# A change to a kernel

A Trainium2 kernel in raw Bass. Each change is traced through the code before it is run; then its result is given, and at the end why.

## The inputs

The reference program's inputs, by name, type and shape:

~~~text
x: float32 [50000, 128]
src: int32 [25000]
dst: int32 [25000]
L0_gnn_W1: float32 [128, 256]
L0_gnn_b1: float32 [256]
L0_gnn_W2: float32 [256, 128]
L0_gnn_b2: float32 [128]
L1_gnn_W_msg: float32 [128, 128]
L1_gnn_b_msg: float32 [128]
L1_gnn_W_att: float32 [256, 1]
L1_gnn_b_att: float32 [1]
L1_gnn_W_ih: float32 [384, 128]
L1_gnn_b_ih: float32 [384]
L1_gnn_W_hh: float32 [384, 128]
L1_gnn_b_hh: float32 [384]
L1_gnn_gamma: float32 [128]
L1_gnn_beta: float32 [128]
~~~

## The kernel

This version passes the check below. Parts that the changes do not touch are left out, as marked.

~~~python
from contextlib import ExitStack
import concourse.bass as bass
import numpy as np
from concourse import mybir
N = 50000
E = 25000
D = 128
P = 128
J = 4
GN = J * P
NG = -(-N // GN)
NP = NG * GN
NT = NG * J
TAIL = N - (NG - 1) * GN
U = 4
KEPT = 54
FREE = NG - KEPT
HS = 7
HU = 2 * HS
ET = -(-E // P)
EP = ET * P
EL = EP + P
QC = 4
QT = NT // QC
DM = D + 2
PAD_DST = 65535
SKIP = 1 << 20
SURE = 1e30
LN_EPS = 1e-5
BN_EPS = 1e-5
ALU = mybir.AluOpType
ACT = mybir.ActivationFunctionType
AX_X = mybir.AxisListType.X
F32 = mybir.dt.float32
I32 = mybir.dt.int32
F16 = mybir.dt.float16
BF16 = mybir.dt.bfloat16
class Group:
    def __init__(self, i, c, kept=None, unroll=U):
        self.i, self.c, self.unroll = i, c, unroll
        self.index = i * unroll + c
        self.fixed = isinstance(i, int)
        self.kept = self.index >= FREE if self.fixed else kept
    def slot(self, k):
        return self.c % k
    def done(self):
        return self.i * self.unroll + (self.c + 1)
    def freed(self, k):
        return self.i * self.unroll + (self.c + 1 - k)
    def pairs(self):
        return self.i * (self.unroll // 2) + (self.c + 1) // 2
    def dma(self, k, n=1):
        return self.i * (16 * n * (self.unroll // k)) + 16 * n * (self.c // k + 1)
    def dma_freed(self, k, n=1):
        return self.i * (16 * n * (self.unroll // k)) + 16 * n * (self.c // k)
def groups_of_slot(u, k):
    return len(range(u, NG, k))
def wait_all_dmas(eng, slots, n=1, groups=NG):
    for u, sem in enumerate(slots):
        eng.wait_ge(sem, 16 * n * len(range(u, groups, len(slots))))
def wait(eng, sem, value):
    if isinstance(value, int) and value <= 0:
        return
    eng.wait_ge(sem, value)
def in_register(eng, value):
    return value if isinstance(value, int) else eng.to_reg(value)
def run_pass(eng, step, lag, kept_only=False, unroll=U):
    def at(i, u, kept=None):
        def group_of(stage_lag):
            g = Group(i, u - stage_lag, kept, unroll)
            return None if g.fixed and not (FREE if kept_only else 0) <= g.index < NG else g
        return group_of
    first, border, last = -(-(lag + unroll) // unroll), FREE // unroll, NG // unroll
    if not kept_only:
        for t in range(first * unroll):
            step(at(t // unroll, t % unroll))
        with eng.Fori(first, border) as i:
            for u in range(unroll):
                step(at(i, u, False))
    for t in range(border * unroll, (border + first) * unroll):
        step(at(t // unroll, t % unroll))
    with eng.Fori(border + first, last) as i:
        for u in range(unroll):
            step(at(i, u, True))
    for t in range(last * unroll, NG + lag):
        step(at(t // unroll, t % unroll))
def build_gnn(nc, x, src, dst, w1, b1, w2, b2, wmsg, bmsg, watt, batt, wih, bih, whh, bhh, gamma, beta, out):
    ctx = ExitStack()
    with ctx:
        def sb(name, shape, dt=F32):
            return ctx.enter_context(nc.sbuf_tensor(name, shape, dt))
        def sem(name):
            return ctx.enter_context(nc.semaphore(name))
        def sems(name, k):
            return [sem(f"{name}{u}") for u in range(k)]
        XP = nc.dram_tensor("XP", [NG, P, J * D], F32).ap()
        G2 = nc.dram_tensor("G2", [NG, P, J * D], F32).ap()
        MT = nc.dram_tensor("MT", [NG, P, J * DM], F32).ap()
        SUM = nc.dram_tensor("SUM", [NG, P, J * D], F32).ap()
        SUMM = nc.dram_tensor("SUMM", [NG, P, J * DM], F32).ap()
        OWN = nc.dram_tensor("OWN", [NG, P, J * D], F32).ap()
        YT = nc.dram_tensor("YT", [NG, P, GN], F32).ap()
        HT = nc.dram_tensor("HT", [NG, P, GN], F32).ap()
        AD = nc.dram_tensor("AD", [NG, P, J], F32).ap()
        xp_rows = XP.rearrange("g p (j d) -> (g p j) d", d=D)
        g2_rows = G2.rearrange("g p (j d) -> (g p j) d", d=D)
        mt_rows = MT.rearrange("g p (j d) -> (g p j) d", d=DM)
        sum_rows = SUM.rearrange("g p (j d) -> (g p j) d", d=D)
        summ_rows = SUMM.rearrange("g p (j d) -> (g p j) d", d=DM)
        def group_of_table(table, g):
            return table[bass.ds(g.index, 1)].rearrange("a p n -> (a p) n")
        bank = [ctx.enter_context(nc.psum_tensor(f"bank{b}", [P, 512], F32)) for b in range(8)]
        bank_r, bank_n = (bank[2], bank[6]), (bank[5], bank[7])
        ident = sb("ident", [P, P])
        ones = sb("ones", [P, P])
        before = sb("before", [P, P])
        after = sb("after", [P, P])
        col_n = sb("col_n", [P, P])
        part_n = sb("part_n", [P, 1])
        tile_h = sb("tile_h", [P, NT], F16)
        tile_base = sb("tile_base", [P, NT])
        sum_row = sb("sum_row", [P, NT])
        w1_sb = sb("w1_sb", [P, 2 * P])
        w2_sb = sb("w2_sb", [P, 2, D])
        wm_sb = sb("wm_sb", [P, DM])
        wih_sb = sb("wih_sb", [P, 3 * D])
        whh_sb = sb("whh_sb", [P, 3 * D])
        b1_sb = sb("b1_sb", [P, 2])
        bih_sb = sb("bih_sb", [P, 3])
        bhh_sb = sb("bhh_sb", [P, 3])
        brz_sb = sb("brz_sb", [P, 2])
        gb_sb = sb("gb_sb", [P, 2])
        batt_sb = sb("batt_sb", [P, 1])
        b2_row = sb("b2_row", [P, D])
        bm_row = sb("bm_row", [P, DM])
        eps_sb = sb("eps_sb", [P, 2])
        ROWI = sb("ROWI", [P, NT], I32)
        LOC = sb("LOC", [P, NT])
        DINV = sb("DINV", [P, NT])
        slow = sb("slow", [P, 1])
        fast = sb("fast", [P, 1])
        slow_i = sb("slow_i", [P, 1], I32)
        def several(name, n, shape, dt=F32):
            return [sb(f"{name}{u}", shape, dt) for u in range(n)]
        zeros = sb("zeros", [P, J * DM])
        e_src = sb("e_src", [P, ET], I32)
        e_dst = sb("e_dst", [P, ET], I32)
# ... lines 148 to 161 left out
        def two(name, shape, dt=F32):
            return [sb(f"{name}{u}", shape, dt) for u in range(2)]
        rowi = several("rowi", 2, [P, 2 * J], I32)
        scl = several("scl", 4, [P, J])
# ... lines 166 to 173 left out
        st_d = several("st_d", 4, [P, J])
        st_v = several("st_v", 4, [P, J])
        st_q = several("st_q", 4, [P, J])
        st_r = several("st_r", 4, [P, J])
        st_m = several("st_m", 4, [P, J])
        p_s = several("p_s", 4, [P, 2 * J])
        p_d = several("p_d", 4, [P, 2 * J])
        p_v = several("p_v", 4, [P, 2 * J])
        p_q = several("p_q", 4, [P, 2 * J])
        p_r = several("p_r", 4, [P, 2 * J])
        p_m = several("p_m", 4, [P, 2 * J])
        hsum = sb("hsum", [P, NG])
        hsq = sb("hsq", [P, NG])
        bn = sb("bn", [P, 8])
        gath = several("gath", 4, [P, J, DM])
        pst6 = [tile[:].rearrange("p j d -> p (j d)")[:, 0:2 * J * 6].rearrange("p (j s) -> p j s", s=6) for tile in gath]
        onehot = several("onehot", 2, [P, J, P])
        keep = sb("keep", [P, KEPT * GN])
        def kept(g, at=0, n=GN):
            return keep[:, bass.ds((g.index - FREE) * GN + at, n)]
        first_steps = ExitStack()
        def early(name, shape, dt=F32):
            return first_steps.enter_context(nc.sbuf_tensor(name, shape, dt))
        dst_e = early("dst_e", [P, ET], I32)
        src_e = early("src_e", [P, ET], I32)
        hi_i = early("hi_i", [P, ET], I32)
        lo_i = early("lo_i", [P, ET], I32)
        hi_f = early("hi_f", [P, ET])
        lo_f = early("lo_f", [P, ET])
        oh_hi = early("oh_hi", [P, HS, NT], BF16)
        oh_lo = early("oh_lo", [P, HS, P], BF16)
        cnt = early("cnt", [P, NT])
        deg = early("deg", [P, NT])
        root = early("root", [P, NT])
        t_a = early("t_a", [P, NT])
        t_b = early("t_b", [P, NT])
        tile_cnt = early("tile_cnt", [P, QC])
        start_i = early("start_i", [P, QC], I32)
        win_src = early("win_src", [P, QC, P], I32)
        win_dst = early("win_dst", [P, QC, P], I32)
        win_t = early("win_t", [P, QC, P], I32)
        win_u = early("win_u", [P, QC, P], I32)
        win_sf = early("win_sf", [P, QC, P])
        win_df = early("win_df", [P, QC, P])
        held = early("held", [P, 1])
        first_steps.close()
        pages = several("page", 28, [P, J * DM])[::-1]
        def names(*counts):
            left = iter(pages)
            return [[next(left)[:, 0:GN] for _ in range(n)] for n in counts]
        s_x, s_o = names(4, 4)
        a_x, a_xb, a_v, a_s, a_T, a_h0, a_h1, a_g, a_r = names(4, 4, 2, 2, 2, 2, 2, 4, 4)
        n_r, n_z, n_y, n_T = names(4, 4, 4, 4)
        n_m = pages[16:20]
        c_y, c_ad, c_h, c_a, c_r, c_z, c_u, c_n, c_t, c_d, c_e, c_sq, c_junk = names(4, 4, 4, 2, 2, 2, 2, 2, 1, 1, 2, 1, 1)
        o_h, o_y, o_t, o_o = names(4, 4, 4, 4)
        loaded = sem("loaded")
        w_loaded = sem("w_loaded")
        consts = sem("consts")
        zeroed = sem("zeroed")
        oh_ready = sem("oh_ready")
        oh_used = sem("oh_used")
        deg_plus = sem("deg_plus")
        rooted = sem("rooted")
        cnt_copied = sem("cnt_copied")
        tile_cnts = sem("tile_cnts")
        tile_cnts_sb = sem("tile_cnts_sb")
        starts = sem("starts")
        starts_sb = sem("starts_sb")
        windows = sem("windows")
        windows_f = sem("windows_f")
        windows_T = sem("windows_T")
        held_rows = sem("held_rows")
# ... lines 247 to 250 left out
        def gathered(n, g):
            return g.dma(4, J) + 16 * J * n * groups_of_slot(g.slot(4), 4)
        block = ctx.enter_context(nc.Block())
        gen = {k: sem("q_" + k) for k in "clear idx colT rows rows2 msg same prod att attd new out place total".split()}
# ... lines 255 to 269 left out
        W_LOADS = 15
        CONSTS = 9
        CLEARS = 1
        def general_clear(sp, n, table, width):
            flag = sp.value_load(slow_i[0:1, 0:1], min_val=0, max_val=1)
            with sp.If(flag > 0):
                with sp.Fori(0, NG) as g:
                    sp.dma_start(table[bass.ds(g, 1)].rearrange("a p n -> (a p) n"), zeros[:, 0:J * width])\
                      .then_inc(gen["clear"], 16)
        def general_pool(pool, n, rows, sums, width):
            q = gen
            flag = pool.value_load(slow_i[0:1, 0:1], min_val=0, max_val=1)
            with pool.If(flag > 0):
                pool.wait_ge(q["clear"], 16 * NG * (n + 1))
                last_row = pool.to_reg(NP - 1)
                with pool.Fori(0, ET) as t:
# ... lines 286 to 288 left out
                    pool.indirect_dma_start(e_msg[:, 0:width], None, rows, bass.IndirectOffsetOnAxis(ap=one_src[:, 0:1], axis=0),
                                            bounds_check=last_row, oob_is_err=False).then_inc(q["rows"], 16)
                    pool.indirect_dma_start(e_sum[:, 0:width], None, sums, bass.IndirectOffsetOnAxis(ap=one_tab[:, 0:1], axis=0),
                                            bounds_check=last_row, oob_is_err=False).then_inc(q["rows2"], 16)
                    if n == 2:
                        pool.indirect_dma_start(e_tgt[:, 0:width], None, rows, bass.IndirectOffsetOnAxis(ap=one_tab[:, 0:1], axis=0),
                                                bounds_check=last_row, oob_is_err=False).then_inc(q["attd"], 16)
                    pool.wait_ge(ready, 1)
                    pool.wait_ge(q["new"], tiles)
                    pool.indirect_dma_start(sums, bass.IndirectOffsetOnAxis(ap=one_out[:, 0:1], axis=0), e_new[:, 0:width], None,
                                            bounds_check=last_row, oob_is_err=False).then_inc(q["out"], 16)
                pool.wait_ge(q["out"], 16 * ET * (n + 1))
        def general_act(act, n):
            flag = act.value_load(slow_i[0:1, 0:1], min_val=0, max_val=1)
            with act.If(flag > 0):
                q = gen
                with act.Fori(0, ET) as t:
                    act.wait_ge(q["msg"], t + 1)
                    nc.scalar.activation(e_att[:, 1:2], e_att[:, 0:1], ACT.Sigmoid, bias=batt_sb[:, 0:1]).then_inc(q["att"], 1)
        def general_tensor(pe, n, width):
            flag = pe.value_load(slow_i[0:1, 0:1], min_val=0, max_val=1)
            q = gen
            with pe.If(flag > 0):
                with pe.Fori(0, ET) as t:
                    pe.wait_ge(q["idx"], t + (n * ET + 1))
                    nc.tensor.transpose(bank[5][:, 0:P], e_col[:], ident[:]).then_inc(q["colT"], 1)
                    pe.wait_ge(q["same"], t + (n * ET + 1))
                    nc.tensor.matmul(bank[6][:, 0:width], e_same[:], e_msg[:, 0:width], start=True, stop=True).then_inc(q["prod"], 1)
        def general_vector(dve, n, width, link):
            flag = dve.value_load(slow_i[0:1, 0:1], min_val=0, max_val=1)
            q = gen
            with dve.If(flag > 0):
                with dve.Fori(0, ET) as t:
                    nc.vector.tensor_copy(one_src[:], e_src[:, bass.ds(t, 1)])
                    nc.vector.tensor_copy(one_tab[:], e_dst[:, bass.ds(t, 1)])
                    nc.vector.tensor_copy(one_f[:, 0:1], e_dstf[:, bass.ds(t, 1)])
                    nc.vector.tensor_scalar(e_col[:], ones[:], e_dstf[:, bass.ds(t, 1)], None, ALU.mult).then_inc(q["idx"], 1)
                    dve.wait_ge(q["colT"], t + (n * ET + 1))
                    dve.wait_ge(q["idx"], t + (n * ET + 1))
                    nc.vector.tensor_scalar(e_same[:], bank[5][:, 0:P], one_f[:, 0:1], None, ALU.is_equal).then_inc(q["place"], 1)
                    dve.wait_ge(q["place"], t * 3 + (3 * n * ET + 1))
                    nc.vector.tensor_tensor_reduce(e_junk[:], e_same[:], after[:], 1.0, 0.0, ALU.mult, ALU.add, one_f[:, 1:2])\
# ... lines 331 to 336 left out
                    if n == 2:
# ... lines 338 to 340 left out
                        dve.wait_ge(q["att"], t + 1)
                        nc.vector.tensor_scalar(e_msg[:, 0:width], e_msg[:, 0:width], e_att[:, 1:2], None, ALU.mult).then_inc(q["same"], 1)
                    else:
                        dve.wait_ge(q["place"], t * 3 + (3 * n * ET + 3))
                        nc.vector.tensor_copy(one_f[:, 1:2], one_f[:, 0:1]).then_inc(q["same"], 1)
                    dve.wait_ge(q["prod"], t + (n * ET + 1))
                    nc.vector.tensor_tensor(e_new[:, 0:width], e_sum[:, 0:width], bank[6][:, 0:width], ALU.add).then_inc(q["total"], 1)
                    dve.wait_ge(q["total"], t + (n * ET + 1))
                    if n == 2:
# ... lines 350 to 354 left out
        def _(sp):
# ... lines 356 to 369 left out
            with sp.Fori(0, KEPT) as i:
                sp.dma_start(keep[:, bass.ds(i * GN, GN)], x[bass.ds(i + FREE, 1)].rearrange("a p n -> (a p) n")).then_inc(kept_in, 16)
            def scale(group_of):
                if (g := group_of(0)) and not g.kept:
                    k = g.slot(4)
                    wait(sp, s_done, g.freed(4))
                    sp.dma_start(s_x[k], group_of_table(x, g)).then_inc(s_in[k], 16)
                if g := group_of(3):
                    k = g.slot(4)
                    done, half = in_register(sp, g.done()), in_register(sp, g.done() - FREE)
                    wait(sp, s_done, done)
                    if g.kept:
                        wait(sp, s_half, half)
                    sp.dma_start(group_of_table(XP, g), s_o[k]).then_inc(s_st[k], 16)
# ... lines 384 to 387 left out
            def conv(group_of):
                if (g := group_of(0)) and not g.kept:
                    k = g.slot(4)
                    wait(sp, a_xbs, g.freed(4))
                    sp.dma_start(a_x[k], group_of_table(x, g)).then_inc(a_in[k], 16)
                if g := group_of(6):
                    k = g.slot(4)
                    wait(sp, a_gs, g.done())
                    sp.dma_start(group_of_table(G2, g), a_g[k]).then_inc(a_st[k], 16)
                    wait(sp, a_rs, g.done())
                    sp.dma_start(group_of_table(OWN, g), a_r[k]).then_inc(a_st[k], 16)
# ... lines 399 to 417 left out
            def gru(group_of):
                if g := group_of(0):
                    k = g.slot(4)
                    wait(sp, c_las, g.freed(4))
                    sp.dma_start(c_ad[k], AD[bass.ds(g.index, 1)].rearrange("a p j -> a (p j)").to_broadcast([P, GN]))\
                      .then_inc(c_ina[k], 16)
                if g := group_of(2):
                    k = g.slot(4)
                    wait(sp, c_ds, g.freed(4))
                    wait(sp, c_pz, g.freed(4))
                    sp.dma_start(c_y[k], group_of_table(YT, g)).then_inc(c_iny[k], 16)
                if (g := group_of(7)) and not g.kept:
                    k = g.slot(4)
                    wait(sp, c_hh, g.done())
                    sp.dma_start(group_of_table(HT, g), c_h[k]).then_inc(c_st[k], 16)
            run_pass(sp, gru, 7)
            wait_all_dmas(sp, c_st, 1, FREE)
            sp.wait_ge(c_sqs, NG)
            def final(group_of):
                if g := group_of(0):
                    k = g.slot(4)
                    wait(sp, o_tr, g.freed(4))
                    if not g.kept:
                        wait(sp, o_q, g.freed(4))
                        sp.dma_start(o_h[k], group_of_table(HT, g)).then_inc(o_inh[k], 16)
                    sp.dma_start(o_y[k], group_of_table(YT, g)).then_inc(o_iny[k], 16)
                if g := group_of(9):
                    k = g.slot(4)
                    wait(sp, o_oo, g.done())
                    sp.dma_start(group_of_table(out, g), o_o[k]).then_inc(o_st[k], 16)
            run_pass(sp, final, 9, unroll=8)
            wait_all_dmas(sp, o_st)
        @block.gpsimd
        def _(pool):
            exact = dict(allow_small_or_imprecise_dtypes=True)
            nc.gpsimd.iota(tile_h[:], [[1, NT]], base=0, channel_multiplier=0, **exact).then_inc(consts, 1)
            nc.gpsimd.iota(col_n[:], [[1, P]], base=0, channel_multiplier=0, **exact).then_inc(consts, 1)
            nc.gpsimd.iota(part_n[:], [[0, 1]], base=0, channel_multiplier=1, **exact).then_inc(consts, 1)
            nc.gpsimd.iota(tile_base[:], [[P, NT]], base=0, channel_multiplier=0, **exact).then_inc(consts, 1)
            nc.gpsimd.iota(sum_row[:], [[GN, NG], [1, J]], base=0, channel_multiplier=J, **exact).then_inc(consts, 1)
            nc.gpsimd.memset(ones[:], 1.0).then_inc(consts, 1)
            pool.wait_ge(consts, 6)
            for m, op, base, step in ((ident, ALU.is_equal, 0, -1), (before, ALU.is_gt, 0, 1)):
                nc.gpsimd.affine_select(out=m[:], in_=ones[:], compare_op=op, fill=0.0, base=base,
                                        pattern=[[step, P]], channel_multiplier=-step).then_inc(consts, 1)
            nc.gpsimd.affine_select(out=after[:], in_=ones[:], compare_op=ALU.is_gt, fill=0.0, base=0,
                                    pattern=[[-1, P]], channel_multiplier=1).then_inc(consts, 1)
            pool.wait_ge(starts_sb, 1)
            for arr, win in ((src, win_src), (dst, win_dst)):
                flat = arr.rearrange("(a b) -> a b", b=1)
                for c in range(QC):
                    nc.gpsimd.indirect_dma_start(win[0:QT, c, :], None, flat,
                                                 bass.IndirectOffsetOnAxis(ap=start_i[0:QT, c:c + 1], axis=0)).then_inc(windows, 16)
            def gathers(n, table, sum_table, width, used_rows):
                last_row = pool.to_reg(NP - 1)
                def step(group_of, rows):
                    g = group_of(0)
                    k = g.slot(4)
                    pair = rowi[k // 2]
                    copied = in_register(pool, g.i * (U // 2) + (g.c // 2 + 1) + n * (NG // 2))
                    used = in_register(pool, g.freed(4))
                    if k % 2 == 0:
                        reads = in_register(pool, gathered(n, g) - 16 * J)
# ... lines 481 to 483 left out
                        wait(pool, landed[k + 1], reads2)
                        nc.gpsimd.tensor_copy(pair[:], ROWI[:, bass.ds(g.index * J, 2 * J)]).then_inc(idx, 1)
                    pool.wait_ge(ready, 1)
                    if k % 2 == 0:
                        wait(pool, idx, copied)
                    wait(pool, used_rows, used)
                    for j in range(J):
                        nc.gpsimd.indirect_dma_start(gath[k][:, j, 0:width], None, rows,
                                                     bass.IndirectOffsetOnAxis(ap=pair[:, k % 2 * J + j:k % 2 * J + j + 1], axis=0),
                                                     bounds_check=last_row, oob_is_err=False).then_inc(landed[k], 16)
                flag = pool.value_load(slow_i[0:1, 0:1], min_val=0, max_val=1)
                with pool.If(flag < 1):
# ... lines 496 to 513 left out
        def _(act):
# ... lines 515 to 519 left out
            def scale(group_of):
                if g := group_of(0):
                    k = g.slot(4)
                    wait(act, s_done, g.freed(4))
                    if g.kept:
                        wait(act, s_half, g.freed(4) - FREE)
                    nc.scalar.activation(scl[k][:], DINV[:, bass.ds(g.index * J, J)], ACT.Copy).then_inc(s_dd, 1)
                    if not g.kept:
                        wait(act, s_in[k], g.dma(4))
# ... lines 529 to 585 left out
            def gru(group_of):
# ... lines 587 to 619 left out
                if g := group_of(5):
                    k = g.slot(4)
                    wait(act, c_hh, g.done())
                    wait(act, c_sqs, g.done() - 1)
                    n = TAIL if g.fixed and g.index == NG - 1 else GN
                    nc.scalar.activation(c_sq[0][:, 0:n], kept(g, 0, n) if g.kept else c_h[k], ACT.Square,
                                         accum_out=hsq[:, bass.ds(g.index, 1)]).then_inc(c_sqs, 1)
            act.wait_ge(bn_ok, 1)
            run_pass(act, gru, 5)
# ... lines 629 to 632 left out
            def final(group_of):
                if (g := group_of(3)) and g.c % 2:
                    k = g.slot(8) // 2
                    wait(act, o_var, g.pairs())
                    nc.scalar.activation(p_q[k][:], p_v[k][:], ACT.Sqrt, bias=eps_sb[:, 0:1], scale=1.0 / D).then_inc(o_root, 1)
                if g := group_of(6):
                    k = g.slot(4)
                    wait(act, o_rs, Group(g.i, g.c // 2 * 2 + 1, unroll=8).pairs())
                    wait(act, o_st[k], g.dma_freed(4))
                    for j in range(J):
                        m = g.slot(2) * J + j
                        last = nc.scalar.activation(o_o[k][:, j * D:(j + 1) * D], bank[g.slot(8)][:, j * D:(j + 1) * D], ACT.Identity,
                                                    bias=p_m[g.slot(8) // 2][:, m:m + 1], scale=p_r[g.slot(8) // 2][:, m:m + 1])
                    last.then_inc(o_oo, 1)
            run_pass(act, final, 6, unroll=8)
        @block.vector
        def _(dve):
            count = [0]
            def link(ins):
                count[0] += 1
                ins.then_inc(dchain, 1)
                dve.wait_ge(dchain, count[0])
            nc.vector.memset(bm_row[:, D:DM], 0.0).then_inc(zeroed, 1)
            nc.vector.memset(eps_sb[:, 0:1], LN_EPS)
            link(nc.vector.memset(eps_sb[:, 1:2], BN_EPS))
            dve.wait_ge(loaded, 32)
            nc.vector.tensor_scalar(hi_i[:], dst_e[:], 7, None, ALU.logical_shift_right)
            link(nc.vector.tensor_scalar(lo_i[:], dst_e[:], P - 1, None, ALU.bitwise_and))
            nc.vector.tensor_copy(hi_f[:], hi_i[:])
            link(nc.vector.tensor_copy(lo_f[:], lo_i[:]))
            dve.wait_ge(consts, CONSTS)
            def one_hots(i):
                for c in range(HU):
                    if c % 2 == 0:
                        wait(dve, oh_used, i * HU + (c + 2 - HS))
                    s = c % HS
                    nc.vector.tensor_scalar(oh_hi[:, s, :], tile_h[:], hi_f[:, bass.ds(i * HU + c, 1)], None, ALU.is_equal)
                    nc.vector.tensor_scalar(oh_lo[:, s, :], tile_h[:, 0:P], lo_f[:, bass.ds(i * HU + c, 1)], None, ALU.is_equal)\
                      .then_inc(oh_ready, 1)
            one_hots(0)
            with dve.Fori(1, ET // HU) as i:
                one_hots(i)
            dve.wait_ge(oh_used, ET)
            nc.vector.tensor_scalar(deg[:], bank[0][:, 0:NT], 1.0, None, ALU.add).then_inc(deg_plus, 1)
            nc.vector.tensor_copy(cnt[:], bank[0][:, 0:NT]).then_inc(cnt_copied, 1)
            dve.wait_ge(rooted, 1)
            dve.wait_ge(deg_plus, 1)
            link(nc.vector.reciprocal(DINV[:], root[:]))
            link(nc.vector.tensor_tensor(t_a[:], DINV[:], DINV[:], ALU.mult))
            link(nc.vector.tensor_tensor(t_b[:], t_a[:], deg[:], ALU.mult))
            link(nc.vector.tensor_scalar(t_a[:], t_b[:], -0.5, 1.5, ALU.mult, ALU.add))
            nc.vector.tensor_tensor(DINV[:], DINV[:], t_a[:], ALU.mult).then_inc(dinv_ready, 1)
            dve.wait_ge(tile_cnts, 1)
            nc.vector.tensor_copy(tile_cnt[0:QT, :], bank[1][0:QT, 0:QC]).then_inc(tile_cnts_sb, 1)
            dve.wait_ge(starts, 1)
            nc.vector.tensor_copy(start_i[0:QT, :], bank[2][0:QT, 0:QC]).then_inc(starts_sb, 1)
            dve.wait_ge(windows, 16 * 2 * QC)
            q = slice(0, QT)
            def table_row(to, of, tmp):
                link(nc.vector.tensor_scalar(to, of, P - 1, 2, ALU.bitwise_and, ALU.logical_shift_left))
                link(nc.vector.tensor_scalar(tmp, of, 7, J - 1, ALU.logical_shift_right, ALU.bitwise_and))
                link(nc.vector.tensor_tensor(to, to, tmp, ALU.bitwise_or))
                link(nc.vector.tensor_scalar(tmp, of, 9, 9, ALU.logical_shift_right, ALU.logical_shift_left))
                link(nc.vector.tensor_tensor(to, to, tmp, ALU.bitwise_or))
            table_row(win_t[q], win_src[q], win_u[q])
            nc.vector.tensor_copy(win_sf[q], win_t[q])
            nc.vector.tensor_copy(win_df[q], win_dst[q]).then_inc(windows_f, 1)
            dve.wait_ge(windows_T, 1)
            link(nc.vector.tensor_tensor(LOC[:], bank[4][:, 0:NT], tile_base[:], ALU.subtract))
            link(nc.vector.tensor_scalar(t_a[:], LOC[:], 0.0, None, ALU.is_ge))
            link(nc.vector.scalar_tensor_tensor(t_b[:], LOC[:], float(P), t_a[:], ALU.is_lt, ALU.mult))
            nc.vector.tensor_reduce(held[:], t_b[:], AX_X, ALU.add).then_inc(held_rows, 1)
            link(nc.vector.scalar_tensor_tensor(t_a[:], t_b[:], -float(SKIP), bank[3][:, 0:NT], ALU.mult, ALU.add))
            link(nc.vector.tensor_scalar(t_a[:], t_a[:], float(SKIP), None, ALU.add))
            dve.wait_ge(held_sum, 1)
            nc.vector.tensor_scalar(slow[:], bank[5][:, 0:1], float(E), None, ALU.not_equal)
            nc.vector.tensor_scalar(slow_i[:], bank[5][:, 0:1], float(E), None, ALU.not_equal)
            link(nc.vector.tensor_scalar(fast[:], bank[5][:, 0:1], float(E), None, ALU.is_equal))
            link(nc.vector.tensor_scalar(t_b[:], sum_row[:], slow[:, 0:1], None, ALU.mult))
            link(nc.vector.scalar_tensor_tensor(ROWI[:], t_a[:], fast[:, 0:1], t_b[:], ALU.mult, ALU.add))
            link(nc.vector.tensor_scalar(held[:], part_n[:], slow[:, 0:1], None, ALU.mult))
            link(nc.vector.tensor_scalar(LOC[:], LOC[:], fast[:, 0:1], held[:, 0:1], ALU.mult, ALU.add))
            dve.wait_ge(w_loaded, 16 * W_LOADS)
# ... lines 716 to 723 left out
            def scale(group_of):
                if g := group_of(0):
                    k = g.slot(4)
                    wait(dve, s_dd, g.done())
                    wait(dve, s_st[k], g.dma_freed(4))
                    for j in range(3):
                        last = nc.vector.tensor_scalar(s_o[k][:, j * D:(j + 1) * D], kept(g, j * D, D),
                                                       scl[k][:, j:j + 1], None, ALU.mult)
                    last.then_inc(s_half, 1)
# ... lines 733 to 738 left out
            def by_tile(rows):
                return rows.rearrange("p (j d) -> p j d", j=J)
            def one_hot(g, used, made):
                wait(dve, used, g.freed(2))
                nc.vector.tensor_tensor(onehot[g.slot(2)][:], tile_of_slot,
                                        LOC[:, bass.ds(g.index * J, J)].unsqueeze(2).to_broadcast([P, J, P]),
                                        ALU.is_equal).then_inc(made, 1)
            def conv(group_of):
                if g := group_of(0):
                    one_hot(g, a_agg, a_oh)
                if g := group_of(1):
                    k = g.slot(4)
                    wait(dve, a_scaled, g.freed(4))
                    nc.vector.tensor_copy(scl[k][:], DINV[:, bass.ds(g.index * J, J)]).then_inc(s_dd, 1)
                    if not g.kept:
                        wait(dve, a_in[k], g.dma(4))
# ... lines 755 to 763 left out
                if g := group_of(5):
                    k = g.slot(4)
                    nc.vector.tensor_copy(scl2[k][:], DINV[:, bass.ds(g.index * J, J)]).then_inc(n_dd, 1)
                    wait(dve, a_out, g.done())
                    wait(dve, a_st[k], g.dma_freed(4, 2))
# ... lines 769 to 779 left out
                if g := group_of(1):
                    k = g.slot(4)
                    wait(dve, a_rs, g.freed(4))
                    nc.vector.tensor_tensor(by_tile(a_xb[k]), by_tile(kept(g) if g.kept else a_x[k]), row_b2, ALU.add).then_inc(a_xbs, 1)
            run_pass(dve, conv, 5)
            general_vector(dve, 1, D, link)
            wait_all_dmas(dve, a_st, 2)
            def norm(group_of):
# ... lines 788 to 798 left out
                if g := group_of(0):
                    one_hot(g, n_agg, n_oh)
                    k = g.slot(4)
                    wait(dve, n_zz, g.freed(4))
                    nc.vector.tensor_copy(scl2[k][:], DINV[:, bass.ds(g.index * J, J)]).then_inc(n_dd, 1)
                if g := group_of(6):
                    k = g.slot(4)
# ... lines 806 to 822 left out
            def row_stats(g, rows_of, s6, used):
                k = g.slot(4)
                wait(dve, used, g.freed(4))
                for j in range(J):
                    last = nc.vector.bn_stats(st6[k][:, j, :], rows_of(j))
                last.then_inc(s6, 1)
# ... lines 829 to 854 left out
            def gru(group_of):
                if g := group_of(1):
                    one_hot(g, c_agg, c_oh)
                if g := group_of(0):
                    k = g.slot(2)
                    wait(dve, c_las, g.freed(2))
                    nc.vector.tensor_copy(loc_g[k][:], LOC[:, bass.ds(g.index * J, J)]).then_inc(c_dd, 1)
                if g := group_of(3):
                    k = g.slot(2)
# ... lines 864 to 898 left out
                if g := group_of(4):
# ... lines 900 to 911 left out
                    nc.vector.scalar_tensor_tensor(h, c_e[k][:, 0:n], 1.0, c_n[k][:, 0:n], ALU.mult, ALU.add,
                                                   accum_out=hsum[:, bass.ds(g.index, 1)]).then_inc(c_hh, 1)
            run_pass(dve, gru, 4)
            dve.wait_ge(c_sqs, NG)
# ... lines 916 to 920 left out
            link(nc.vector.scalar_tensor_tensor(bn[:, 4:5], bn[:, 1:2], 1.0 / N, bn[:, 4:5], ALU.mult, ALU.subtract))
            nc.vector.tensor_scalar(bn[:, 2:3], bn[:, 4:5], 0.0, None, ALU.max).then_inc(bn_v, 1)
            dve.wait_ge(bn_r, 1)
            link(nc.vector.reciprocal(bn[:, 4:5], bn[:, 3:4]))
# ... lines 925 to 928 left out
            def final(group_of):
                if g := group_of(0):
# ... lines 931 to 933 left out
                    wait(dve, o_tr, g.freed(4))
                    nc.vector.tensor_scalar(o_t[k], kept(g) if g.kept else o_h[k], bn[:, 5:6], bn[:, 6:7],
                                            ALU.mult, ALU.add).then_inc(o_q, 1)
                if g := group_of(2):
                    k = g.slot(4)
                    wait(dve, o_tr, g.done())
                    wait(dve, o_var, Group(g.i, g.c // 2 * 2 - 7, unroll=8).pairs())
                    for j in range(J):
                        last = nc.vector.bn_stats(pst6[g.slot(8) // 2][:, g.slot(2) * J + j, :], bank[g.slot(8)][:, j * D:(j + 1) * D])
                    last.then_inc(o_s6, 1)
                e = group_of(5)
                if e and e.c % 2 == 0:
                    e = None
                if (g := group_of(2)) and g.c % 2 == 0:
                    g = None
                if e:
                    k = e.slot(8) // 2
                    wait(dve, o_root, e.pairs())
                    nc.vector.reciprocal(p_r[k][:], p_q[k][:]).then_inc(o_dq, 1)
                if g:
                    k = g.slot(8) // 2
                    wait(dve, o_s6, g.done())
                    wait(dve, o_oo, g.freed(8))
                    part = [pst6[k][:, :, n:n + 1].rearrange("p j a -> p (j a)") for n in range(6)]
                    nc.vector.tensor_tensor(p_d[k][:], part[1], part[4], ALU.subtract).then_inc(o_sd, 1)
                    nc.vector.tensor_tensor(p_s[k][:], part[1], part[4], ALU.add)
                    nc.vector.tensor_tensor(p_v[k][:], part[2], part[5], ALU.add)
                    wait(dve, o_sd, g.i * 8 + (g.c // 2 * 2 + 1))
                    nc.vector.tensor_tensor(p_d[k][:], p_d[k][:], p_d[k][:], ALU.mult).then_inc(o_sd, 1)
                if e:
                    k = e.slot(8) // 2
                    wait(dve, o_dq, e.pairs())
                    nc.vector.scalar_tensor_tensor(p_m[k][:], p_s[k][:], -0.5, p_r[k][:], ALU.mult, ALU.mult).then_inc(o_rs, 1)
                if g:
                    k = g.slot(8) // 2
                    wait(dve, o_sd, g.i * 8 + (g.c // 2 * 2 + 2))
                    nc.vector.scalar_tensor_tensor(p_v[k][:], p_d[k][:], D / 4.0, p_v[k][:], ALU.mult, ALU.add).then_inc(o_var, 1)
            run_pass(dve, final, 5, unroll=8)
        @block.tensor
        def _(pe):
            def count_edges(i, first, last):
                for c in range(HU):
                    pe.wait_ge(oh_ready, i * HU + (c + 1))
                    nc.tensor.matmul(bank[0][:, 0:NT], oh_lo[:, c % HS, :], oh_hi[:, c % HS, :], start=first and c == 0,
                                     stop=last and c == HU - 1, skip_group_check=True).then_inc(oh_used, 1)
            count_edges(0, True, False)
            with pe.Fori(1, ET // HU - 1) as i:
                count_edges(i, False, False)
            count_edges(ET // HU - 1, False, True)
            pe.wait_ge(consts, CONSTS)
            pe.wait_ge(cnt_copied, 1)
            for c in range(QC):
                last = nc.tensor.matmul(bank[1][0:QT, c:c + 1], cnt[:, c * QT:(c + 1) * QT], ones[:, 0:1], start=True, stop=True)
            last.then_inc(tile_cnts, 1)
            pe.wait_ge(tile_cnts_sb, 1)
            for c in range(QC):
                for b in range(c):
                    nc.tensor.matmul(bank[2][0:QT, c:c + 1], ones[0:QT, 0:QT], tile_cnt[0:QT, b:b + 1], start=(b == 0), stop=False)
                last = nc.tensor.matmul(bank[2][0:QT, c:c + 1], before[0:QT, 0:QT], tile_cnt[0:QT, c:c + 1], start=(c == 0), stop=True)
            last.then_inc(starts, 1)
            pe.wait_ge(windows_f, 1)
            for win, b in ((win_sf, 3), (win_df, 4)):
                for c in range(QC):
                    last = nc.tensor.transpose(bank[b][:, c * QT:(c + 1) * QT], win[0:QT, c, :], ident[0:QT, 0:QT])
            last.then_inc(windows_T, 1)
            pe.wait_ge(held_rows, 1)
            nc.tensor.matmul(bank[5][:, 0:1], ones[:], held[:], start=True, stop=True).then_inc(held_sum, 1)
            pe.wait_ge(w_loaded, 16 * W_LOADS)
            pe.wait_ge(ready, 1)
            general_tensor(pe, 0, D)
            def sums(n, g, made, agg):
                k = g.slot(2)
                wait(pe, made, g.done())
                wait(pe, landed[g.slot(4)], gathered(n, g))
                for j in range(J):
                    last = nc.tensor.matmul(bank[k][:, j * D:(j + 1) * D], onehot[k][:, j, :], gath[g.slot(4)][:, j, 0:D],
                                            start=True, stop=True)
                last.then_inc(agg, 1)
            def conv(group_of):
# ... lines 1013 to 1015 left out
                if g := group_of(2):
                    wait(pe, a_scaled, g.done())
                    wait(pe, a_trc, g.done() - 1)
                    for j in range(J):
                        last = nc.tensor.transpose(bank[2][:, j * P:(j + 1) * P], a_s[g.slot(2)][:, j * D:(j + 1) * D], ident[:])
                    last.then_inc(a_tr, 1)
                if g := group_of(3):
# ... lines 1023 to 1039 left out
            def norm(group_of):
# ... lines 1041 to 1050 left out
                if g := group_of(5):
                    wait(pe, n_trc, g.done())
                    if g.kept:
                        wait(pe, n_hk, g.freed(2) - FREE)
                        nc.tensor.matmul(bank[6 + g.slot(2)][:], whh_sb[:, 2 * D:3 * D], n_T[g.slot(4)],
                                         start=True, stop=True).then_inc(n_hn, 1)
                    wait(pe, n_mc, g.done() - 1)
                    for j in range(J):
# ... lines 1059 to 1065 left out
            def gru(group_of):
                if g := group_of(3):
# ... lines 1068 to 1072 left out
                    wait(pe, c_aT, g.done())
                    nc.tensor.matmul(bank_r[k][:], wih_sb[:, 0:D], a, start=False, stop=True).then_inc(c_pr, 1)
                    if not g.kept:
                        wait(pe, c_t1, g.done() - 1)
                        nc.tensor.matmul(bank[4][:], whh_sb[:, 2 * D:3 * D], y, start=True, stop=True).then_inc(c_ph, 1)
                    wait(pe, c_t2, g.freed(2))
                    nc.tensor.matmul(bank_n[k][:], wih_sb[:, 2 * D:3 * D], a, start=True, stop=True).then_inc(c_pi, 1)
                    wait(pe, c_zs, g.done() - 1)
                    nc.tensor.matmul(bank[3][:], whh_sb[:, D:2 * D], y, start=True, stop=False)
                    nc.tensor.matmul(bank[3][:], wih_sb[:, D:2 * D], a, start=False, stop=True).then_inc(c_pz, 1)
                if g := group_of(1):
                    k = g.slot(2)
# ... lines 1085 to 1110 left out
_INS = ["x", "src", "dst", "W1", "b1", "W2", "b2", "W_msg", "b_msg", "W_att", "b_att", "W_ih", "b_ih", "W_hh", "b_hh", "gamma", "beta"]
def kernel(**inputs):
# ... lines 1113 to 1120 left out
    def columns(v):
        return np.ascontiguousarray(v.reshape(-1, P).T)
# ... lines 1123 to 1130 left out
    args = [nc.dram_tensor(f"in_{k}", arrays[k].shape, mybir.dt.from_np(arrays[k].dtype), kind="ExternalInput").ap() for k in _INS]
    result = nc.dram_tensor("out_y", [NG, P, J * D], F32, kind="ExternalOutput").ap()
# ... lines 1133 to 1137 left out
~~~

## The check

Each version is built for the chip and then run in the instruction-level simulator with its race detector on. The run must end, and the outputs must be finite and agree with the reference within bounds. A version can fail by a data race, a semaphore race, a deadlock, NaN or inf, wrong values, a read of memory that it has not written, or a refusal by the build. The simulator fills memory that was never written with NaN and refuses most reads of bytes that still belong to an earlier tile.

## Change 1, to the kernel above

~~~diff
--- before.py
+++ after.py
@@ -15,9 +15,11 @@
 U = 4
 KEPT = 54
 FREE = NG - KEPT
-HS = 7
-HU = 2 * HS
+HB = 4
+HS = 4
 ET = -(-E // P)
+HN = ET // (2 * HB)
+HR = ET // 2 - HN * HB
 EP = ET * P
 EL = EP + P
 QC = 4
@@ -117,7 +119,6 @@
         after = sb("after", [P, P])
         col_n = sb("col_n", [P, P])
         part_n = sb("part_n", [P, 1])
-        tile_h = sb("tile_h", [P, NT], F16)
         tile_base = sb("tile_base", [P, NT])
         sum_row = sb("sum_row", [P, NT])
         w1_sb = sb("w1_sb", [P, 2 * P])
@@ -198,10 +199,8 @@
         src_e = early("src_e", [P, ET], I32)
         hi_i = early("hi_i", [P, ET], I32)
         lo_i = early("lo_i", [P, ET], I32)
-        hi_f = early("hi_f", [P, ET])
-        lo_f = early("lo_f", [P, ET])
-        oh_hi = early("oh_hi", [P, HS, NT], BF16)
-        oh_lo = early("oh_lo", [P, HS, P], BF16)
+        hi_f = early("hi_f", [P, ET // 2, 2], F16)
+        lo_f = early("lo_f", [P, ET // 2, 2], F16)
         cnt = early("cnt", [P, NT])
         deg = early("deg", [P, NT])
         root = early("root", [P, NT])
@@ -216,6 +215,9 @@
         win_sf = early("win_sf", [P, QC, P])
         win_df = early("win_df", [P, QC, P])
         held = early("held", [P, 1])
+        col_h = early("col_h", [P, NT, 2], F16)
+        oh_lo = early("oh_lo", [P, HS, HB, P, 2], BF16)
+        oh_hi = early("oh_hi", [P, HS, HB, NT, 2], BF16)
         first_steps.close()
         pages = several("page", 28, [P, J * DM])[::-1]
         def names(*counts):
@@ -450,7 +452,7 @@
         @block.gpsimd
         def _(pool):
             exact = dict(allow_small_or_imprecise_dtypes=True)
-            nc.gpsimd.iota(tile_h[:], [[1, NT]], base=0, channel_multiplier=0, **exact).then_inc(consts, 1)
+            nc.gpsimd.iota(col_h[:], [[1, NT], [0, 2]], base=0, channel_multiplier=0, **exact).then_inc(consts, 1)
             nc.gpsimd.iota(col_n[:], [[1, P]], base=0, channel_multiplier=0, **exact).then_inc(consts, 1)
             nc.gpsimd.iota(part_n[:], [[0, 1]], base=0, channel_multiplier=1, **exact).then_inc(consts, 1)
             nc.gpsimd.iota(tile_base[:], [[P, NT]], base=0, channel_multiplier=0, **exact).then_inc(consts, 1)
@@ -658,21 +660,18 @@
             dve.wait_ge(loaded, 32)
             nc.vector.tensor_scalar(hi_i[:], dst_e[:], 7, None, ALU.logical_shift_right)
             link(nc.vector.tensor_scalar(lo_i[:], dst_e[:], P - 1, None, ALU.bitwise_and))
-            nc.vector.tensor_copy(hi_f[:], hi_i[:])
-            link(nc.vector.tensor_copy(lo_f[:], lo_i[:]))
+            nc.vector.tensor_copy(hi_f[:].rearrange("p n b -> p (n b)"), hi_i[:])
+            link(nc.vector.tensor_copy(lo_f[:].rearrange("p n b -> p (n b)"), lo_i[:]))
             dve.wait_ge(consts, CONSTS)
-            def one_hots(i):
-                for c in range(HU):
-                    if c % 2 == 0:
-                        wait(dve, oh_used, i * HU + (c + 2 - HS))
-                    s = c % HS
-                    nc.vector.tensor_scalar(oh_hi[:, s, :], tile_h[:], hi_f[:, bass.ds(i * HU + c, 1)], None, ALU.is_equal)
-                    nc.vector.tensor_scalar(oh_lo[:, s, :], tile_h[:, 0:P], lo_f[:, bass.ds(i * HU + c, 1)], None, ALU.is_equal)\
-                      .then_inc(oh_ready, 1)
-            one_hots(0)
-            with dve.Fori(1, ET // HU) as i:
-                one_hots(i)
-            dve.wait_ge(oh_used, ET)
+            for n in range(HN + 1):
+                slot, at, pairs = n % HS, n * HB, HB if n < HN else HR
+                wait(dve, oh_used, n + 1 - HS)
+                def one_hot_pairs(made, parts, width):
+                    return nc.vector.tensor_tensor(made[:, slot, 0:pairs], col_h[:, 0:width, :].unsqueeze(1).to_broadcast([P, pairs, width, 2]),
+                                                   parts[:, at:at + pairs, :].unsqueeze(2).to_broadcast([P, pairs, width, 2]), ALU.is_equal)
+                one_hot_pairs(oh_lo, lo_f, P)
+                one_hot_pairs(oh_hi, hi_f, NT).then_inc(oh_ready, 1)
+            dve.wait_ge(oh_used, HN + 1)
             nc.vector.tensor_scalar(deg[:], bank[0][:, 0:NT], 1.0, None, ALU.add).then_inc(deg_plus, 1)
             nc.vector.tensor_copy(cnt[:], bank[0][:, 0:NT]).then_inc(cnt_copied, 1)
             dve.wait_ge(rooted, 1)
@@ -971,15 +970,15 @@
             run_pass(dve, final, 5, unroll=8)
         @block.tensor
         def _(pe):
-            def count_edges(i, first, last):
-                for c in range(HU):
-                    pe.wait_ge(oh_ready, i * HU + (c + 1))
-                    nc.tensor.matmul(bank[0][:, 0:NT], oh_lo[:, c % HS, :], oh_hi[:, c % HS, :], start=first and c == 0,
-                                     stop=last and c == HU - 1, skip_group_check=True).then_inc(oh_used, 1)
-            count_edges(0, True, False)
-            with pe.Fori(1, ET // HU - 1) as i:
-                count_edges(i, False, False)
-            count_edges(ET // HU - 1, False, True)
+            for n in range(HN + 1):
+                slot, pairs = n % HS, HB if n < HN else HR
+                pe.wait_ge(oh_ready, n + 1)
+                for b in range(pairs):
+                    for c in range(2):
+                        last = nc.tensor.matmul(bank[0][:, 0:NT], oh_lo[:, slot, b, :, c], oh_hi[:, slot, b, :, c],
+                                                start=n == 0 and b + c == 0, stop=n == HN and b == pairs - 1 and c == 1,
+                                                skip_group_check=True)
+                last.then_inc(oh_used, 1)
             pe.wait_ge(consts, CONSTS)
             pe.wait_ge(cnt_copied, 1)
             for c in range(QC):
~~~

### Trace

1. The hunks in order.
 - Constants: HU goes; HB=4 and HS=4 arrive; ET=196, HN=196//8=24, HR=98-96=2.
 - `tile_h` (784 B, long-lived) is removed.
 - `hi_f`, `lo_f` become [P,98,2] F16, 392 B each. The old `oh_hi`, `oh_lo` leave the middle of the early region.
 - `col_h`, `oh_lo` and `oh_hi` become the last three early tensors.
 - The GpSimd iota writes `col_h`.
 - VectorE: the copies into `hi_f`/`lo_f`, and 25 batches of two `tensor_tensor` that use `oh_ready`/`oh_used`.
 - TensorE: 25 batches of matmuls go into bank 0.

2. Does the batching cover every edge column? Batches 0..23 take 4 pairs each, at=0,4,..,92, so 96 pairs. Batch 24 has at=96, pairs=HR=2, ending at pair 98. 98 pairs times 2 is 196 columns = ET. TensorE issues 24*8+4=196 matmuls. `start` holds only at n=0,b=0,c=0; `stop` only at n=24,b=1,c=1. No other printed group opens in bank 0 meanwhile, so the has_written bits accumulate one sum.

3. Semaphores. VectorE waits `oh_used` >= n+1-4. n=0..3 give values up to 0 and no wait; n=4 waits for 1, the end of batch 0 in slot 0; n=12 waits for 9, the end of batch 8 in slot 0; n=24 waits for 21, the end of batch 20 in slot 0. TensorE waits `oh_ready` >= n+1, reaching 25. `dve.wait_ge(oh_used, HN + 1)` wants 25 and 25 increments exist. The increment sits on the last matmul of a batch, and matmuls complete in program order. `oh_hi` carries the increment after `oh_lo` on the strictly FIFO VectorE. The counts close, with no cycle.

4. Values. `hi_f` holds dst>>7, at most 511 for the pad 65535; `lo_f` at most 127; `col_h` at most 391. All are integers exact in fp16. 511 matches no column below 392, so pads count nowhere. The interleaving matches: column 2n+c of the flat copy is `hi_f[:, n, c]`, compared with `col_h[:, w, c]` = w, and TensorE reads the same c on both operands.

5. Legality. `made[:, slot, 0:pairs]` is [P,4,128,2] or [P,4,392,2]; each input has three free dimensions with one zero step. The three-pattern VectorE form has 3-D patterns, which these match. All start at partition 0, so the different-quadrant hang does not arise. Stationary operand is 128 columns at step 2, moving 392 columns at step 2, output 1568 B within one 2 KiB bank. bf16 operands are ordinary.

6. First writes. `col_h` is written by the first iota with a `consts` increment, and `dve.wait_ge(consts, CONSTS)` still needs 9: six, then two, then one. `hi_f` and `lo_f` are written before the `link` wait on the later copy. No printed reader of `tile_h` is left; the definition of `tile_of_slot` is left out.

7. Space of the early region, bytes per partition. dst_e, src_e, hi_i, lo_i: 3136. hi_f, lo_f: 784. cnt, deg, root, t_a, t_b: 7840. tile_cnt, start_i: 32. Four integer windows: 8192. win_sf, win_df: 4096. held: 4. That is 24084. col_h 1568 gives 25652; oh_lo 4*4*128*2*2=8192 gives 33844; oh_hi 4*4*392*2*2=25088 gives 58932. The pages take 28*2080=58240. The old peak was 784+58240=59024 over the same base, the new one 58932. Padding of each tensor could move this by tens of bytes. The whole total cannot be formed because tensors are left out, but growth is about nil.

8. Which pages do the early tensors lie under now? `first_steps.close()` frees the region and `pages` takes the same bytes. With `[::-1]`, `s_x` takes pages 27..24, bytes 49920..58240, and `s_o` takes 41600..49920. The old early sum was 3136+1568+5488+1792+7840+32+12288+4=32148, which ended far below 41600. `oh_hi` now covers 33844..58932, including all of `s_x` and `s_o`. A slot of `oh_hi` is 6272 B: slot 2 starts at 46388, slot 3 at 52660. So `s_x` lies over parts of slots 2 and 3, live from batches 2 and 3 until batches 22 and 23.

9. Is `s_o` safe? VectorE writes it in scale, after its own wait for 25 in `oh_used`. The ScalarE path goes through `DINV`; its gate is partly left out, but `DINV` itself is produced after that wait. This half raises no fault in what is printed.

10. Is `s_x` safe? SP runs `wait(sp, s_done, g.freed(4))` and then `sp.dma_start(s_x[k], group_of_table(x, g))`. For the static groups 0..3, freed(4) is -3,-2,-1,0, and `wait` returns without a wait for such values. Before them stands `with sp.Fori(0, KEPT)`, 54 loads into `keep`, also with no printed wait. The four loads therefore depend on neither `oh_used` nor `dinv_ready` in any printed line. From group 4 on, `s_done` >= 1 implies scaled data and so a finished count.

11. Could timing or an unseen line order them? The 54 kept loads are 14 MB, about 40 µs at 358 GB/s, but SP does not wait for them before issuing the rest, and time is no ordering. VectorE needs (1024+3136)/2/0.96 ns, about 2.2 µs per batch, over 50 µs in all, so real overlap is plausible. SP lines 356 to 369 and 384 to 387 are left out. A wait on the old total of `oh_used` there would have needed a changed number, and the diff changes nothing in SP; a wait on another semaphore stays possible. The former layout needed no such wait for the one-hots, because nothing early reached 49920.

12. Weighing. Counts, values, operands and slot reuse close. The unordered pair is SP's DMA into `s_x[0..3]` against VectorE writes and TensorE reads of `oh_hi` slots 2 and 3. A race detector should report this before any wrong degree shows. A pass remains possible if an unprinted SP wait orders the loads after the counting. The forecast is a data race on SBUF.

Verdict before the run: it fails with a data race (chance of passing: 40 in 100).

### Result

The version failed with a data race.

~~~text
RaceCondition: Single-core race (core 0)
WRITE(page27) without proper synchronization with prior op READ(oh_hi) which is PE instruction #125, but this WRITE is only synchronized with PE instructions through #0. The current op is SDMA packets on HWDGE queue of SP (qSPDynamicHW) engines 0,1,2,3,4,5,6,7,8,9,10,11,12,13,14,15 (#71 on engine 0).
Prior Instruction I-11195 :  PE Matmult out=[dt.float32@bank0_set:[[512, 128], [1, 392]]] in=[dt.bfloat16@oh_hi_set+10976:[[12544, 128], [2, 392]], dt.bfloat16@oh_lo_set+3584:[[4096, 128], [2, 128]]] start_tensor_calc=False stop_tensor_calc=False tile_size=(128, 128) tile_position=(0, 0) 
Current Instruction I-90 :  SP DMACopy out=[dt.float32@page27_set:[[520, 128], [1, 512]]] in=[dt.float32@in_x_set:[[512, 128], [1, 512]]] queue=qSPDynamicHW mode=Copy oob_is_err=True cce_op=AluOpType.bypass single_packet=False ant_dge_precooked=True  update:S[s_in0]+=16
~~~

## Trying a fix

Step 10 found it: page27 is `s_x[0]`, loaded by SP with `s_in0`, and `oh_hi+10976` is slot 3, pair 2, c=0, read by PE #125. SP needs the finished count before its first `s_x` load; a wait after the `keep` loads covers all four pages and keeps the batches.

~~~diff
--- before.py
+++ after.py
@@ -372,4 +372,5 @@
             with sp.Fori(0, KEPT) as i:
                 sp.dma_start(keep[:, bass.ds(i * GN, GN)], x[bass.ds(i + FREE, 1)].rearrange("a p n -> (a p) n")).then_inc(kept_in, 16)
+            sp.wait_ge(oh_used, HN + 1)
             def scale(group_of):
                 if (g := group_of(0)) and not g.kept:
~~~

The wait for 25 follows every matmul that reads `oh_hi`, and each matmul follows the VectorE writes of its slot, so the loads into pages 27 to 24 come after both. TensorE makes exactly 25 increments. A deadlock would need a left-out SP load, issued later, that the counting depends on; that is unlikely. The writers of `s_o` already follow `DINV`. The remaining risk is a second race in left-out lines that the first message hid. Chance of passing: 88 in 100.

The patched version passed the check.

The pass confirms that ordering the first four `s_x` loads after the count removes the race; the patched version was not run on a chip. The patch cures the fault and gives up the overlap of those loads with the counting. Slot 3 is last read in batch 23, so by the sizes in steps 7 and 8 a wait for 24 would do for these four pages. A smaller `HS` could mend the layout instead, if it is small enough: by the same sizes, `HS = 2` ends the early region at 42292, below `s_x`, while `HS = 3` ends it at 50612, still over `s_x[3]`. That ScalarE's `s_o` write follows `DINV` rests partly on left-out lines.

## Why change 1 failed

The deciding rule, from the code and the message, is that the first new write to reused bytes must be ordered after every earlier read and write of them. Before the change the layout gave that protection: the early region ended at 32148, below the pages of `s_x` and `s_o`. A chip could be harmed too (not run): engines are unsynchronized without semaphores, so one-hots or loaded rows can be overwritten.

The trace in hindsight. The forecast was right. Step 10 decided it, with steps 7 and 8 giving the addresses; these hold. Step 11 rested on left-out SP lines and on a guess that an old `oh_used` wait would have had to change. The result settles that doubt and the one in step 12, since nothing ordered the load after the PE reads. The padding left open in step 7 did not matter, because the overlap of the two operands is wide.

To carry over. When early buffers that share bytes with later pages grow or move, recompute where they end, find the pages they now cover, and check that each page's first write is ordered after the last early read and write of those bytes, by a direct wait or through a chain of waits, including first trips whose wait value is zero or below.
